# A change to a kernel

A Trainium2 kernel in raw Bass for eight cores. Each change is traced through the code before it is run; then its result is given, and at the end why.

## The inputs

From the reference program:

~~~python
kernel_name = 'mk_recurrent_d1_jaxref_1024_2796e7'
def setup_inputs(seed: int = 0):
    np.random.seed(seed)
    _w = jnp.asarray
    def _L0_attn_setup():
        import jax, jax.numpy as jnp
        import numpy as np
        PALACE_N = 64
        PALACE_BLOCK = 8
        def _palace_base():
            pid = jnp.arange(PALACE_N) // PALACE_BLOCK
            intra = pid[:, None] == pid[None, :]
            return jnp.where(intra, 1.0, 0.5).astype(jnp.float32)
        def _get_mask(T, inter_palace_weight):
            base = _palace_base()
            ii = jnp.arange(T) % PALACE_N
            base_T = base[ii[:, None], ii[None, :]]
            intra = (base_T == 1.0).astype(jnp.float32)
            inter = (base_T < 1.0).astype(jnp.float32)
            return intra + jax.nn.sigmoid(inter_palace_weight) * inter
        key = jax.random.key(seed)
        ks = jax.random.split(key, 5)
        B, T, D = (4, 2048, 1024)
        x = jax.random.normal(ks[0], (B, T, D), dtype=jnp.float32)
        s = 1.0 / np.sqrt(D)
        Wq = jax.random.normal(ks[1], (D, D), dtype=jnp.float32) * s
        Wk = jax.random.normal(ks[2], (D, D), dtype=jnp.float32) * s
        Wv = jax.random.normal(ks[3], (D, D), dtype=jnp.float32) * s
        inter_palace_weight = jnp.float32(0.1)
        return {'x': x, 'Wq': Wq, 'Wk': Wk, 'Wv': Wv, 'inter_palace_weight': inter_palace_weight}
    _L0_attn_in = _L0_attn_setup()
    def _L0_ffn_setup():
        import jax, jax.numpy as jnp
        import numpy as np
        EPS = 1e-05
        def _quantize(W):
            gamma = jnp.mean(jnp.abs(W))
            return jnp.clip(jnp.round(W / (gamma + EPS)), -1.0, 1.0)
        key = jax.random.key(seed)
        k_x, k_w1, k_b1, k_w2, k_b2 = jax.random.split(key, 5)
        n_embd = 1024
        d_ff = 4 * n_embd
        B, S = (4, 4096)
        bound1 = 1.0 / np.sqrt(n_embd)
        bound2 = 1.0 / np.sqrt(d_ff)
        x = jax.random.normal(k_x, (B, S, n_embd), dtype=jnp.float32)
        W1 = jax.random.uniform(k_w1, (d_ff, n_embd), jnp.float32, -bound1, bound1)
        b1 = jax.random.uniform(k_b1, (d_ff,), jnp.float32, -bound1, bound1)
        W2 = jax.random.uniform(k_w2, (n_embd, d_ff), jnp.float32, -bound2, bound2)
        b2 = jax.random.uniform(k_b2, (n_embd,), jnp.float32, -bound2, bound2)
        return {'x': x, 'W1': W1, 'b1': b1, 'W2': W2, 'b2': b2}
    _L0_ffn_in = _L0_ffn_setup()
    _d = {
        "L0_attn_x": _L0_attn_in["x"],
        "L0_attn_Wq": _L0_attn_in["Wq"],
        "L0_attn_Wk": _L0_attn_in["Wk"],
        "L0_attn_Wv": _L0_attn_in["Wv"],
        "L0_attn_inter_palace_weight": _L0_attn_in["inter_palace_weight"],
        "L0_ffn_W1": _L0_ffn_in["W1"],
        "L0_ffn_b1": _L0_ffn_in["b1"],
        "L0_ffn_W2": _L0_ffn_in["W2"],
        "L0_ffn_b2": _L0_ffn_in["b2"],
    }
    _x0 = _d["L0_attn_x"]
    _d["L0_attn_x"] = jax.random.normal(jax.random.fold_in(jax.random.key(seed), 1), (8, 2048, 1024), dtype=_x0.dtype)
    del _x0
    return _d
~~~

## The kernel

This version passes the check below.

~~~python
import contextlib
import numpy as np
import concourse.bass as bass
import concourse.mybir as mybir
from concourse.bass_utils import run_bass_kernel_spmd
F32 = mybir.dt.float32
BF16 = mybir.dt.bfloat16
AF = mybir.ActivationFunctionType
ALU = mybir.AluOpType
AX = mybir.AxisListType
T, D, F = 2048, 1024, 4096
H, HD = 16, 64
HP = H // 2
DC = D // 128
KC = T // 128
TS = T // 512
NQ = 4
FCQ = F // NQ // 128
NITP = HP * TS
NGR = NITP * KC // 2
NGAM = F * D // (128 * 2048)
ARENA = 206816
XR = 4
PR = 4
QR = 4
SR = 3
GR = 3
ER = 8
PRE = [("K", 0, 0), ("Q", 0), ("K", 0, 1), ("K", 0, 2), ("K", 0, 3)]
FFN = []
for _q in range(NQ):
    FFN += [("F1", _q, fc, ts) for fc in range(FCQ) for ts in range(TS)]
    FFN += [("F2", _q, dc, ts) for dc in range(DC) for ts in range(TS)]
F_OF = {u: i for i, u in enumerate(FFN)}
THR_SLOT = (30, 58)
FFN_FROM = 32
def build_slots():
    slot = [None] * NGR
    for i in range(1, NITP):
        slot[8 * i - 3] = ("Q", i)
    for hp in range(1, HP):
        for ts, back in enumerate((16, 13, 10, 7)):
            slot[32 * hp - back] = ("K", hp, ts)
    for k in range(2):
        assert slot[THR_SLOT[k]] is None
        slot[THR_SLOT[k]] = ("THR", k)
    free = [g for g in range(NGR) if slot[g] is None]
    vs = [("V", tc) for tc in range(KC)]
    fs = list(FFN)
    for g in free:
        if vs:
            slot[g] = vs.pop(0)
        elif g >= FFN_FROM:
            slot[g] = fs.pop(0)
    return slot, fs
SLOT, TAIL = build_slots()
UNITS = PRE + [u for u in SLOT if u is not None] + TAIL
NPRE = len(PRE)
NATT = len(UNITS) - len(TAIL)
U_OF = {u: i for i, u in enumerate(UNITS)}
LASTF2 = [("F2", NQ - 1, dc, ts) for dc in range(DC) for ts in range(TS)]
BANK = [6 + i % 2 if i < NATT else (i - NATT) % 8 for i in range(len(UNITS))]
ON_ACT = {u for u in TAIL if u[0] == "F1"} | set(LASTF2)
EV_AT = {}
_n = [0, 0]
for _u in UNITS:
    _n[_u in ON_ACT] += 1
    EV_AT[_u] = _n[_u in ON_ACT]
GAM_AT = {}
for _i in range(NGAM):
    GAM_AT.setdefault(4 + (3 * _i) // 2, []).append(_i)
for _i in range(NGAM):
    GAM_AT.setdefault(29 + (7 * _i) // 4, []).append(NGAM + _i)
THR_EV = {THR_SLOT[0] + 1: 0, THR_SLOT[1] + 1: 1}
NQZ = len(FFN) // 4
def quant_after(f):
    return f // 4 + 2 if f % 4 == 1 and f // 4 + 2 < NQZ else None
STAGE = []
for _g in range(NGR + 1):
    STAGE += [("gam", i) for i in GAM_AT.get(_g, [])]
    if THR_EV.get(_g) == 0:
        STAGE += [("qz", 0), ("qz", 1)]
    if _g >= 1 and SLOT[_g - 1] in F_OF:
        if quant_after(F_OF[SLOT[_g - 1]]) is not None:
            STAGE.append(("qz", quant_after(F_OF[SLOT[_g - 1]])))
for _u in TAIL:
    if quant_after(F_OF[_u]) is not None:
        STAGE.append(("qz", quant_after(F_OF[_u])))
assert len(STAGE) == 2 * NGAM + NQZ
def perm_for(t):
    pid = (np.arange(t) % 64) // 8
    return np.argsort(pid, kind="stable")
def build_nc():
    nc = bass.Bass("TRN2", target_bir_lowering=False)
    xP = nc.dram_tensor("xP", [T, D], F32, kind="ExternalInput").ap()
    xT = nc.dram_tensor("xT", [D, T], F32, kind="ExternalInput").ap()
    wqd = nc.dram_tensor("wqb", [HP * 128, DC * 128], F32, kind="ExternalInput").ap()
    wkd = nc.dram_tensor("wkb", [HP * 128, DC * 128], F32, kind="ExternalInput").ap()
    wvd = nc.dram_tensor("wvb", [2 * 128, DC * 512], F32, kind="ExternalInput").ap()
    w1d = nc.dram_tensor("w1b", [F, D], F32, kind="ExternalInput").ap()
    w2d = nc.dram_tensor("w2b", [F, D], F32, kind="ExternalInput").ap()
    b1d = nc.dram_tensor("b1r", [128, F // 128], F32, kind="ExternalInput").ap()
    b2d = nc.dram_tensor("b2r", [128, DC], F32, kind="ExternalInput").ap()
    ipwd = nc.dram_tensor("ipw", [128, 1], F32, kind="ExternalInput").ap()
    idd = nc.dram_tensor("ident", [128, 128], BF16, kind="ExternalInput").ap()
    outT = nc.dram_tensor("outT", [D, T], F32, kind="ExternalOutput").ap()
    arena = nc.alloc_sbuf_tensor("arena", [128, ARENA], mybir.dt.uint8).ap()
    def at(off, cols, dtype):
        return arena[0:128, off:off + cols * (2 if dtype == BF16 else 4)].bitcast(dtype)
    vt = at(2 * T, HP * KC * 192, BF16)
    s_of = [at(0 if p == 0 else 2 * T + 2 * KC * 192 * (p - 1), T, BF16) for p in range(HP)]
    o = 2 * T + 2 * HP * KC * 192
    o_xn = o
    xn = at(o, DC * T, BF16)
    o += 2 * DC * T
    o_att = o
    qb = [at(o + 2048 * i, 1024, BF16) for i in range(2)]
    o += 4096
    kb = [at(o + 2 * T * i, T, BF16) for i in range(2)]
    o += 4 * T
    pt = [at(o + 2048 * i, 1024, BF16) for i in range(PR)]
    o += 2048 * PR
    wq = at(o, 1024, BF16)
    wk = at(o + 2048, 1024, BF16)
    o += 4096
    un = [at(o + 1024 * i, 512, BF16) for i in range(2)]
    lnd = at(o + 2048, 512, F32)
    rcp = at(o + 4096, 512, BF16)
    o += 5120
    xr = [at(o_xn + 2048 * i, 512, F32) for i in range(ER)]
    ot = [at(o_att + 2048 * i, 512, F32) for i in range(ER)]
    cb = at(o_att + 2048 * ER, 512, F32)
    gb = [at(o_att + 2048 * ER + 2048 + 1024 * i, 512, BF16) for i in range(2)]
    assert o_att + 2048 * ER + 4096 <= o
    o_y = o
    y = at(o, DC * T, BF16)
    o += 2 * DC * T
    o_h = o
    h = at(o, FCQ * T, BF16)
    o += 2 * FCQ * T
    gam = [at(o_y + 8192 * i, 2048, F32) for i in range(GR)]
    wv = [at(o_h + 20480, DC * 512, BF16), at(o_y + 8192 * GR, DC * 512, BF16)]
    xs = [at(o_h + 4096 * i, 1024, F32) for i in range(XR)]
    xh = [at(o_h + 16384 + 2048 * i, 1024, BF16) for i in range(2)]
    stg = [at(o + 4096 * i, 1024, F32) for i in range(SR)]
    o += 4096 * SR
    wz = [at(o + 2048 * i, 1024, BF16) for i in range(QR)]
    o += 2048 * QR
    lt = at(o, 1024, BF16)
    o += 2048
    ident = at(o, 128, BF16)
    o += 256
    b1r = at(o, F // 128, F32)
    o += 128
    b2r = at(o, DC, F32)
    o += 32
    gred = at(o, 2 * NGAM, F32)
    o += 128
    gsum = [at(o + 32 * i, 1, F32) for i in range(2)]
    thr = [at(o + 64 + 32 * i, 1, F32) for i in range(2)]
    thrn = [at(o + 128 + 32 * i, 1, F32) for i in range(2)]
    o += 192
    onesf = at(o, 128, F32)
    o += 512
    ipwt, sge, sgp, sig, epsT = [at(o + 32 * i, 1, F32) for i in range(5)]
    o += 160
    bst = [at(o + 64 * i, 12, F32) for i in range(2)]
    o += 128
    bmv = [at(o + 32 * i, 2, F32) for i in range(2)]
    lnv = [at(o + 64 + 32 * i, 1, F32) for i in range(2)]
    rsd = [at(o + 128 + 32 * i, 1, F32) for i in range(2)]
    o += 192
    biasm4 = at(o, 1, F32)
    o += 32
    assert o <= ARENA, o
    PS = nc.alloc_psum_tensor("PS", [128, 4096], F32).ap()
    PSh = PS.bitcast(BF16)
    def bank(i):
        return PS[:, 512 * i:512 * (i + 1)]
    def v_a(hp, kc):
        return vt[:, 192 * (hp * KC + kc):192 * (hp * KC + kc) + 128]
    def v_b(hp, kc):
        return vt[:, 192 * (hp * KC + kc) + 64:192 * (hp * KC + kc) + 192]
    def v_heads(half, kc):
        return vt.rearrange("p (h k a c) -> p h k a c", h=HP, k=KC, a=3)[:, 4 * half:4 * half + 4, kc, 0:3:2, :]
    es = contextlib.ExitStack()
    def sem(name):
        return es.enter_context(nc.semaphore(name))
    d_id, d_b1, d_b2, d_ipw = sem("d_id"), sem("d_b1"), sem("d_b2"), sem("d_ipw")
    d_x = [sem(f"d_x{i}") for i in range(XR)]
    d_wv = [sem(f"d_wv{i}") for i in range(2)]
    d_wq, d_wk = sem("d_wq"), sem("d_wk")
    d_gam = [sem(f"d_gam{i}") for i in range(GR)]
    d_stg = [sem(f"d_stg{i}") for i in range(SR)]
    d_xr = [sem(f"d_xr{i}") for i in range(ER)]
    d_out = [sem(f"d_out{i}") for i in range(ER)]
    p_tr, p_v, p_u, p_s, p_pv = sem("p_tr"), sem("p_v"), sem("p_u"), sem("p_s"), sem("p_pv")
    a_sg, a_lnv, a_rs, a_xn, a_v = sem("a_sg"), sem("a_lnv"), sem("a_rs"), sem("a_xn"), sem("a_v")
    a_exp, a_ln, a_rc, a_u = sem("a_exp"), sem("a_ln"), sem("a_rc"), sem("a_u")
    v_c, v_sg, v_st, v_mv, v_xh = sem("v_c"), sem("v_sg"), sem("v_st"), sem("v_mv"), sem("v_xh")
    v_u, v_n, v_s = sem("v_u"), sem("v_n"), sem("v_s")
    v_gam, v_gs, v_thr, v_lt, v_qz = sem("v_gam"), sem("v_gs"), sem("v_thr"), sem("v_lt"), sem("v_qz")
    v_cb, v_o = sem("v_cb"), sem("v_o")
    def wait_out_of_psum(e, units):
        on_v = [EV_AT[u] for u in units if u not in ON_ACT]
        on_a = [EV_AT[u] for u in units if u in ON_ACT]
        if on_v:
            e.wait_ge(v_u, max(on_v))
        if on_a:
            e.wait_ge(a_u, max(on_a))
    def sync_program(e):
        e.dma_start(out=xs[0][:], in_=xP[0:128, :]).then_inc(d_x[0], 16)
        e.dma_start(out=ident[:], in_=idd[:]).then_inc(d_id, 16)
        e.dma_start(out=ipwt[:], in_=ipwd[:]).then_inc(d_ipw, 16)
        e.dma_start(out=b1r[:], in_=b1d[:]).then_inc(d_b1, 16)
        e.dma_start(out=b2r[:], in_=b2d[:]).then_inc(d_b2, 16)
        for tc in range(1, KC):
            if tc >= XR:
                e.wait_ge(v_xh, tc - XR + 1)
            e.dma_start(out=xs[tc % XR][:], in_=xP[tc * 128:(tc + 1) * 128, :]).then_inc(d_x[tc % XR], 16)
        for kind, i in STAGE:
            if kind == "gam":
                src = (w1d if i < NGAM else w2d)[256 * (i % NGAM):256 * (i % NGAM + 1), :]
                if i >= GR:
                    e.wait_ge(v_gam, i - GR + 1)
                e.dma_start(out=gam[i % GR][:], in_=src.rearrange("(b p) n -> p b n", p=128)
                            ).then_inc(d_gam[i % GR], 16)
            else:
                qi, j = i // 16, i % 16
                row = (qi * 8 + j % 8) * 128
                if i >= SR:
                    e.wait_ge(v_qz, i - SR + 1)
                e.dma_start(out=stg[i % SR][:], in_=(w1d if j < 8 else w2d)[row:row + 128, :]
                            ).then_inc(d_stg[i % SR], 16)
    def gpsimd_program(e):
        e.dma_start(out=wv[0][:], in_=wvd[0:128, :]).then_inc(d_wv[0], 16)
        e.dma_start(out=wk[:], in_=wkd[0:128, :]).then_inc(d_wk, 16)
        e.dma_start(out=wq[:], in_=wqd[0:128, :]).then_inc(d_wq, 16)
        e.wait_ge(v_xh, KC - 4)
        e.dma_start(out=wv[1][:], in_=wvd[128:256, :]).then_inc(d_wv[1], 16)
        for hp in range(1, HP):
            e.wait_ge(p_u, U_OF[("K", hp - 1, TS - 1)] + 1)
            e.dma_start(out=wk[:], in_=wkd[hp * 128:(hp + 1) * 128, :]).then_inc(d_wk, 16)
            e.wait_ge(p_u, U_OF[("Q", hp * TS - 1)] + 1)
            e.dma_start(out=wq[:], in_=wqd[hp * 128:(hp + 1) * 128, :]).then_inc(d_wq, 16)
        e.wait_ge(v_s, NITP)
        e.wait_ge(p_u, U_OF[("F1", NQ - 1, FCQ - 1, TS - 1)] + 1)
        for i in range(len(LASTF2) + ER):
            if i >= ER:
                n = i - ER
                dc, ts = LASTF2[n][2], LASTF2[n][3]
                e.wait_ge(v_o, n + 1)
                e.dma_start(out=outT[dc * 128:(dc + 1) * 128, ts * 512:(ts + 1) * 512],
                            in_=ot[n % ER][:]).then_inc(d_out[n % ER], 16)
            if i < len(LASTF2):
                dc, ts = LASTF2[i][2], LASTF2[i][3]
                e.dma_start(out=xr[i % ER][:], in_=xT[dc * 128:(dc + 1) * 128, ts * 512:(ts + 1) * 512]
                            ).then_inc(d_xr[i % ER], 16)
        for i in range(ER):
            e.wait_ge(d_out[i], 16 * (len(LASTF2) // ER))
    def tensor_program(e):
        def unit(u):
            i = U_OF[u]
            out = bank(BANK[i])
            before = [j for j in range(i) if BANK[j] == BANK[i]]
            if before:
                wait_out_of_psum(e, [UNITS[before[-1]]])
            if u[0] == "K":
                hp, ts = u[1], u[2]
                if ts == 0:
                    e.wait_ge(d_wk, 16 * (hp + 1))
                for c in range(DC):
                    mm = e.matmul(out, wk[:, c * 128:(c + 1) * 128],
                                  xn[:, c * T + ts * 512:c * T + (ts + 1) * 512],
                                  start=(c == 0), stop=(c == DC - 1))
            elif u[0] == "Q":
                hp, ts = u[1] // TS, u[1] % TS
                if ts == 0:
                    e.wait_ge(d_wq, 16 * (hp + 1))
                for c in range(DC):
                    mm = e.matmul(out, wq[:, c * 128:(c + 1) * 128],
                                  xn[:, c * T + ts * 512:c * T + (ts + 1) * 512],
                                  start=(c == 0), stop=(c == DC - 1))
            elif u[0] == "V":
                tc = u[1]
                if tc == 0:
                    e.wait_ge(d_wv[1], 16)
                for c in range(DC):
                    mm = e.matmul(out, xn[:, c * T + tc * 128:c * T + (tc + 1) * 128],
                                  wv[1][:, c * 512:(c + 1) * 512],
                                  start=(c == 0), stop=(c == DC - 1))
            elif u[0] == "THR":
                e.wait_ge(v_gs, u[1] + 1)
                mm = e.matmul(out[:, 0:1], onesf[:], gsum[u[1]][:], start=True, stop=True)
            elif u[0] == "F1":
                n = F_OF[u] // 4
                ts = u[3]
                if ts == 0:
                    e.wait_ge(v_qz, n + 1)
                for c in range(DC):
                    mm = e.matmul(out, wz[n % QR][:, c * 128:(c + 1) * 128],
                                  xn[:, c * T + ts * 512:c * T + (ts + 1) * 512],
                                  start=(c == 0), stop=(c == DC - 1))
            else:
                n = F_OF[u] // 4
                qi, dc, ts = u[1], u[2], u[3]
                last = qi == NQ - 1
                if ts == 0:
                    e.wait_ge(v_qz, n + 1)
                if dc == 0:
                    wait_out_of_psum(e, [("F1", qi, fc, ts) for fc in range(FCQ)])
                if last:
                    wait_out_of_psum(e, [("F2", qi - 1, dc, ts)])
                    e.matmul(out, ident[:], y[:, dc * T + ts * 512:dc * T + (ts + 1) * 512],
                             start=True, stop=False)
                for c in range(FCQ):
                    mm = e.matmul(out, wz[n % QR][:, c * 128:(c + 1) * 128],
                                  h[:, c * T + ts * 512:c * T + (ts + 1) * 512],
                                  start=(c == 0 and not last), stop=(c == FCQ - 1))
            mm.then_inc(p_u, 1)
        def transposes(tc):
            e.wait_ge(v_xh, tc + 1)
            if tc >= 2:
                e.wait_ge(a_xn, tc - 1)
            for c in range(DC):
                mm = e.transpose(PSh[:, 1024 * (tc % 2) + 128 * c:1024 * (tc % 2) + 128 * (c + 1)],
                                 xh[tc % 2][:, c * 128:(c + 1) * 128], ident[:])
            mm.then_inc(p_tr, 1)
        def v_first(tc):
            e.wait_ge(a_xn, tc + 1)
            if tc >= 2:
                e.wait_ge(a_v, tc - 1)
            for c in range(DC):
                mm = e.matmul(bank(2 + tc % 2), xn[:, c * T + tc * 128:c * T + (tc + 1) * 128],
                              wv[0][:, c * 512:(c + 1) * 512], start=(c == 0), stop=(c == DC - 1))
            mm.then_inc(p_v, 1)
        e.wait_ge(d_id, 16)
        for tc in range(KC):
            transposes(tc)
            if tc == 1:
                e.wait_ge(d_wv[0], 16)
            if tc >= 1:
                v_first(tc - 1)
            if tc >= 4 and tc % 4 == 0:
                unit(("K", 0, tc // 4 - 1))
                if tc == 4:
                    unit(("Q", 0))
        v_first(KC - 1)
        unit(("K", 0, TS - 1))
        def scores(g):
            itp, j = g // 8, g % 8
            hp, qs = itp // TS, itp % TS
            if g == 0:
                e.wait_ge(a_xn, KC)
                e.wait_ge(a_v, KC)
            if j == 0:
                wait_out_of_psum(e, [("Q", itp)])
            if j % 2 == 0 and qs == 0:
                wait_out_of_psum(e, [("K", hp, j // 2)])
            q0, q1 = 256, 768
            step = None
            if j // 2 == qs:
                q0, step = (0, 512) if j % 2 == 0 else (256, 512)
            for kc in (2 * j, 2 * j + 1):
                gi = itp * KC + kc
                b = 2 * (kc % 2)
                if gi >= 2:
                    e.wait_ge(a_exp, gi - 1)
                for hh in range(2):
                    rows = slice(64 * hh, 64 * hh + 64)
                    if step is None:
                        rhs = qb[itp % 2][rows, q0:q1]
                    else:
                        rhs = qb[itp % 2].rearrange("p (b s c) -> p b s c", b=2, s=2)[rows, :, q0 // 256, :]
                    mm = e.matmul(bank(b + hh), kb[hp % 2][rows, kc * 128:(kc + 1) * 128], rhs,
                                  start=True, stop=True, tile_position=(64 * hh, 0))
                mm.then_inc(p_s, 1)
        def pv(g):
            itp, j = g // 8, g % 8
            hp = itp // TS
            if j == 0 and itp >= 1:
                e.wait_ge(v_n, 2 * itp)
                e.wait_ge(a_ln, 2 * itp)
            if g == HP // 2 * TS * 8:
                wait_out_of_psum(e, [("V", tc) for tc in range(KC)])
            for kc in (2 * j, 2 * j + 1):
                gi = itp * KC + kc
                e.wait_ge(a_exp, gi + 1)
                e.matmul(bank(4), v_a(hp, kc), pt[gi % PR][:, 0:512], start=(kc == 0), stop=(kc == KC - 1))
                e.matmul(bank(5), v_b(hp, kc), pt[gi % PR][:, 512:1024], start=(kc == 0),
                         stop=(kc == KC - 1)).then_inc(p_pv, 1)
        e.wait_ge(v_c, 4)
        for g in range(NGR):
            scores(g)
            if g >= 1:
                pv(g - 1)
            if SLOT[g] is not None:
                unit(SLOT[g])
        pv(NGR - 1)
        for n, u in enumerate(TAIL):
            if n == 0:
                e.wait_ge(a_exp, NITP * KC)
            if n == 4:
                e.wait_ge(v_n, 2 * NITP)
                e.wait_ge(a_ln, 2 * NITP)
            unit(u)
    def scalar_program(e):
        e.wait_ge(d_ipw, 16)
        e.activation(out=sge[:], in_=ipwt[:], func=AF.Exp, scale=-1.0).then_inc(a_sg, 1)
        def to_xn(tc):
            e.wait_ge(p_tr, tc + 1)
            e.activation(out=xn.rearrange("p (c t) -> p c t", c=DC)[:, :, tc * 128:(tc + 1) * 128],
                         in_=PSh[:, 1024 * (tc % 2):1024 * (tc % 2 + 1)].rearrange("p (c t) -> p c t", c=DC),
                         func=AF.Copy).then_inc(a_xn, 1)
        def to_vt(tc):
            e.wait_ge(p_v, tc + 1)
            e.activation(out=v_heads(0, tc), in_=bank(2 + tc % 2).rearrange("p (h a c) -> p h a c", h=4, a=2),
                         func=AF.Copy).then_inc(a_v, 1)
        e.wait_ge(v_c, 2)
        for tc in range(KC):
            e.wait_ge(v_mv, tc + 1)
            e.activation(out=lnv[tc % 2][:], in_=bmv[tc % 2][:, 1:2], func=AF.Ln,
                         bias=epsT[:, 0:1]).then_inc(a_lnv, 1)
            e.wait_ge(a_lnv, tc + 1)
            if tc >= 2:
                e.wait_ge(v_xh, tc - 1)
            e.activation(out=rsd[tc % 2][:], in_=lnv[tc % 2][:], func=AF.Exp, scale=-0.5).then_inc(a_rs, 1)
            if tc >= 1:
                to_xn(tc - 1)
            if tc >= 2:
                to_vt(tc - 2)
        to_xn(KC - 1)
        to_vt(KC - 2)
        to_vt(KC - 1)
        def exps(gi):
            b = 1024 * (gi % 2)
            e.wait_ge(p_s, gi + 1)
            if gi >= PR:
                e.wait_ge(p_pv, gi - PR + 1)
            e.activation(out=pt[gi % PR][:], in_=PS[:, b:b + 1024], func=AF.Exp,
                         scale=0.125, bias=biasm4[:, 0:1]).then_inc(a_exp, 1)
        def ln_den(itp):
            e.wait_ge(p_pv, (itp + 1) * KC)
            e.activation(out=lnd[0:64, :], in_=bank(4)[64:128, :], func=AF.Ln).then_inc(a_ln, 1)
            e.activation(out=lnd[64:128, :], in_=bank(5)[0:64, :], func=AF.Ln).then_inc(a_ln, 1)
        def recip(itp):
            e.wait_ge(a_ln, 2 * itp + 2)
            if itp >= 1:
                e.wait_ge(v_s, itp)
            e.activation(out=rcp[:], in_=lnd[:], func=AF.Exp, scale=-1.0).then_inc(a_rc, 1)
        for g in range(NGR):
            exps(2 * g)
            if g >= 8 and g % 8 == 0:
                ln_den(g // 8 - 1)
            exps(2 * g + 1)
            if g >= 8 and g % 8 == 1:
                recip(g // 8 - 1)
        ln_den(NITP - 1)
        recip(NITP - 1)
        e.wait_ge(d_b1, 16)
        for u in TAIL:
            if u[0] == "F1":
                qi, fc, ts = u[1], u[2], u[3]
                e.wait_ge(p_u, U_OF[u] + 1)
                e.activation(out=h[:, fc * T + ts * 512:fc * T + (ts + 1) * 512], in_=bank(BANK[U_OF[u]]),
                             func=AF.Relu, bias=b1r[:, qi * FCQ + fc:qi * FCQ + fc + 1]).then_inc(a_u, 1)
            elif u in ON_ACT:
                n = LASTF2.index(u)
                e.wait_ge(p_u, U_OF[u] + 1)
                if n >= 2:
                    e.wait_ge(v_cb, n - 1)
                else:
                    e.wait_ge(v_s, NITP)
                e.activation(out=gb[n % 2][:], in_=bank(BANK[U_OF[u]]), func=AF.Silu).then_inc(a_u, 1)
    def vector_program(e):
        e.memset(epsT[:], 1e-5).then_inc(v_c, 1)
        e.memset(biasm4[:], -4.0).then_inc(v_c, 1)
        e.memset(vt.rearrange("p (h a c) -> p h a c", a=3, c=64)[:, :, 1, :], 1.0).then_inc(v_c, 1)
        e.memset(onesf[:], 1.0).then_inc(v_c, 1)
        def stats(tc):
            e.wait_ge(d_x[tc % XR], 16 * (tc // XR + 1))
            for i in range(2):
                e.bn_stats(out=bst[tc % 2][:, 6 * i:6 * i + 6],
                           in_=xs[tc % XR][:, 512 * i:512 * i + 512]).then_inc(v_st, 1)
            e.wait_ge(v_st, 2 * tc + 2)
            if tc >= 2:
                e.wait_ge(a_lnv, tc - 1)
            e.bn_aggr(out=bmv[tc % 2][:], in_=bst[tc % 2][:]).then_inc(v_mv, 1)
        def normalise(tc):
            e.wait_ge(a_rs, tc + 1)
            e.wait_ge(v_mv, tc + 1)
            if tc >= 2:
                e.wait_ge(p_tr, tc - 1)
            e.tensor_scalar(out=xh[tc % 2][:], in0=xs[tc % XR][:], scalar1=bmv[tc % 2][:, 0:1],
                            scalar2=rsd[tc % 2][:, 0:1], op0=ALU.subtract, op1=ALU.mult).then_inc(v_xh, 1)
        def out_of_psum(u):
            i = U_OF[u]
            src = bank(BANK[i])
            e.wait_ge(p_u, i + 1)
            if u[0] == "K":
                hp, ts = u[1], u[2]
                if hp >= 2:
                    e.wait_ge(p_s, (hp - 1) * TS * KC)
                e.tensor_copy(out=kb[hp % 2][:, ts * 512:(ts + 1) * 512], in_=src).then_inc(v_u, 1)
            elif u[0] == "Q":
                itp = u[1]
                if itp == 0:
                    e.wait_ge(v_sg, 2)
                if itp >= 2:
                    e.wait_ge(p_s, (itp - 1) * KC)
                e.tensor_single_scalar(out=qb[itp % 2][:, 256:768], in_=src, scalar=sig[:, 0:1], op=ALU.mult)
                e.tensor_copy(out=qb[itp % 2].rearrange("p (a c) -> p a c", a=4)[:, 0:4:3, :],
                              in_=src.rearrange("p (a c) -> p a c", a=2)).then_inc(v_u, 1)
            elif u[0] == "V":
                e.tensor_copy(out=v_heads(1, u[1]), in_=src.rearrange("p (h a c) -> p h a c", h=4, a=2)).then_inc(v_u, 1)
            elif u[0] == "THR":
                k = u[1]
                e.tensor_scalar(out=thr[k][:], in0=src[:, 0:1], scalar1=0.5 / (D * F), scalar2=0.5e-5,
                                op0=ALU.mult, op1=ALU.add).then_inc(v_u, 1)
                e.wait_ge(v_u, EV_AT[u])
                e.tensor_single_scalar(out=thrn[k][:], in_=thr[k][:], scalar=-1.0, op=ALU.mult).then_inc(v_thr, 1)
            elif u[0] == "F1":
                qi, fc, ts = u[1], u[2], u[3]
                if F_OF[u] == 0:
                    e.wait_ge(d_b1, 16)
                e.tensor_scalar(out=h[:, fc * T + ts * 512:fc * T + (ts + 1) * 512], in0=src,
                                scalar1=b1r[:, qi * FCQ + fc:qi * FCQ + fc + 1], scalar2=0.0,
                                op0=ALU.add, op1=ALU.max).then_inc(v_u, 1)
            else:
                qi, dc, ts = u[1], u[2], u[3]
                yt = y[:, dc * T + ts * 512:dc * T + (ts + 1) * 512]
                if qi == 0:
                    if (dc, ts) == (0, 0):
                        e.wait_ge(d_b2, 16)
                    e.tensor_single_scalar(out=yt, in_=src, scalar=b2r[:, dc:dc + 1], op=ALU.add).then_inc(v_u, 1)
                else:
                    e.wait_ge(v_u, EV_AT[("F2", qi - 1, dc, ts)])
                    e.tensor_tensor(out=yt, in0=yt, in1=src, op=ALU.add).then_inc(v_u, 1)
        def absolute_sum(i):
            e.wait_ge(d_gam[i % GR], 16 * (i // GR + 1))
            e.tensor_reduce(out=gred[:, i:i + 1], in_=gam[i % GR][:], axis=AX.X, op=ALU.add,
                            apply_absolute_value=True).then_inc(v_gam, 1)
            if i % NGAM == NGAM - 1:
                k = i // NGAM
                e.wait_ge(v_gam, i + 1)
                e.tensor_reduce(out=gsum[k][:], in_=gred[:, k * NGAM:(k + 1) * NGAM], axis=AX.X,
                                op=ALU.add).then_inc(v_gs, 1)
        def quantise(n):
            k = n // 8 % 2
            e.wait_ge(v_thr, k + 1)
            e.wait_ge(d_stg[n % SR], 16 * (n // SR + 1))
            if n >= 1:
                e.wait_ge(v_qz, n)
            e.tensor_single_scalar(out=lt[:], in_=stg[n % SR][:], scalar=thrn[k][:, 0:1],
                                   op=ALU.is_lt).then_inc(v_lt, 1)
            e.wait_ge(v_lt, n + 1)
            if n >= QR:
                e.wait_ge(p_u, U_OF[FFN[4 * (n - QR) + 3]] + 1)
            e.scalar_tensor_tensor(out=wz[n % QR][:], in0=stg[n % SR][:], scalar=thr[k][:, 0:1], in1=lt[:],
                                   op0=ALU.is_gt, op1=ALU.subtract).then_inc(v_qz, 1)
        def numerators(itp):
            e.wait_ge(p_pv, (itp + 1) * KC)
            e.tensor_copy(out=un[itp % 2][0:64, :], in_=bank(4)[0:64, :]).then_inc(v_n, 1)
            e.tensor_copy(out=un[itp % 2][64:128, :], in_=bank(5)[64:128, :]).then_inc(v_n, 1)
        def attended(itp):
            hp, qs = itp // TS, itp % TS
            e.wait_ge(a_rc, itp + 1)
            e.wait_ge(v_n, 2 * itp + 2)
            e.tensor_tensor(out=s_of[hp][:, qs * 512:(qs + 1) * 512], in0=un[itp % 2][:],
                            in1=rcp[:], op=ALU.mult).then_inc(v_s, 1)
        def result(n):
            dc, ts = LASTF2[n][2], LASTF2[n][3]
            e.wait_ge(a_u, EV_AT[LASTF2[n]])
            if n == 0:
                e.wait_ge(v_s, NITP)
            if n >= 1:
                e.wait_ge(v_o, n)
            e.tensor_tensor(out=cb[:], in0=gb[n % 2][:], in1=s_of[dc][:, ts * 512:(ts + 1) * 512],
                            op=ALU.mult).then_inc(v_cb, 1)
            e.wait_ge(d_xr[n % ER], 16 * (n // ER + 1))
            if n >= ER:
                e.wait_ge(d_out[n % ER], 16 * (n // ER))
            e.wait_ge(v_cb, n + 1)
            e.tensor_tensor(out=ot[n % ER][:], in0=cb[:], in1=xr[n % ER][:], op=ALU.add).then_inc(v_o, 1)
        stats(0)
        for tc in range(KC):
            if tc + 1 < KC:
                stats(tc + 1)
            normalise(tc)
            if tc == 0:
                e.wait_ge(a_sg, 1)
                e.tensor_single_scalar(out=sgp[:], in_=sge[:], scalar=1.0, op=ALU.add).then_inc(v_sg, 1)
                e.wait_ge(v_sg, 1)
                e.reciprocal(out=sig[:], in_=sgp[:]).then_inc(v_sg, 1)
            if tc >= 6 and tc % 4 == 2:
                out_of_psum(("K", 0, tc // 4 - 1))
                if tc == 6:
                    out_of_psum(("Q", 0))
        out_of_psum(("K", 0, TS - 1))
        for g in range(NGR + 1):
            done = SLOT[g - 1] if g >= 1 else None
            if done is not None:
                out_of_psum(done)
            if g >= 8 and g % 8 == 0:
                numerators(g // 8 - 1)
            if g >= 8 and g % 8 == 2:
                attended(g // 8 - 1)
            for i in GAM_AT.get(g, []):
                absolute_sum(i)
            if THR_EV.get(g) == 0:
                quantise(0)
                quantise(1)
            if done in F_OF and quant_after(F_OF[done]) is not None:
                quantise(quant_after(F_OF[done]))
        attended(NITP - 1)
        for u in TAIL:
            if u not in ON_ACT:
                out_of_psum(u)
            elif u[0] == "F2":
                result(LASTF2.index(u))
            if quant_after(F_OF[u]) is not None:
                quantise(quant_after(F_OF[u]))
    with nc.Block() as block:
        block.tensor(tensor_program)
        block.scalar(scalar_program)
        block.vector(vector_program)
        block.sync(sync_program)
        block.gpsimd(gpsimd_program)
    es.close()
    return nc
def _blocks(wT, rows, cols):
    k, n = wT.shape[0] // rows, wT.shape[1] // cols
    return np.ascontiguousarray(wT.reshape(k, rows, n, cols).transpose(2, 1, 0, 3)).reshape(n * rows, k * cols)
def _prep_inputs(x, Wq, Wk, Wv, ipw, W1, b1, W2, b2):
    import ml_dtypes
    perm = perm_for(T)
    wqb = _blocks(np.asarray(Wq, dtype=np.float32).T, 128, 128)
    wkb = _blocks(np.asarray(Wk, dtype=np.float32).T, 128, 128)
    wvb = _blocks(np.asarray(Wv, dtype=np.float32).T, 128, 512)
    w1b = _blocks(np.asarray(W1, dtype=np.float32).T, 128, 128)
    w2T = np.asarray(W2, dtype=np.float32).T
    w2b = np.concatenate([_blocks(w2T[q * (F // NQ):(q + 1) * (F // NQ)], 128, 128) for q in range(NQ)])
    b1r = np.ascontiguousarray(np.asarray(b1, dtype=np.float32).reshape(F // 128, 128).T)
    b2r = np.ascontiguousarray(np.asarray(b2, dtype=np.float32).reshape(D // 128, 128).T)
    ipw_ = np.full((128, 1), np.asarray(ipw, dtype=np.float32).reshape(()), dtype=np.float32)
    ident = np.eye(128, dtype=ml_dtypes.bfloat16)
    x = np.asarray(x, dtype=np.float32)
    in_maps = []
    for c in range(x.shape[0]):
        xP = np.ascontiguousarray(x[c][perm])
        in_maps.append({"xP": xP, "xT": np.ascontiguousarray(xP.T), "wqb": wqb, "wkb": wkb, "wvb": wvb,
                        "w1b": w1b, "w2b": w2b, "b1r": b1r, "b2r": b2r, "ipw": ipw_, "ident": ident})
    return in_maps, perm
def kernel(L0_attn_x, L0_attn_Wq, L0_attn_Wk, L0_attn_Wv, L0_attn_inter_palace_weight,
           L0_ffn_W1, L0_ffn_b1, L0_ffn_W2, L0_ffn_b2):
    in_maps, perm = _prep_inputs(L0_attn_x, L0_attn_Wq, L0_attn_Wk, L0_attn_Wv,
                                 L0_attn_inter_palace_weight, L0_ffn_W1, L0_ffn_b1,
                                 L0_ffn_W2, L0_ffn_b2)
    nc = build_nc()
    B = len(in_maps)
    res = run_bass_kernel_spmd(nc, in_maps, core_ids=list(range(B)))
    out = np.empty((B, T, D), dtype=np.float32)
    for c in range(B):
        out[c][perm] = np.asarray(res.results[c]["outT"]).T
    return out
~~~

## The check

Each version is built for the chip and then run in the instruction-level simulator with its race detector on. The run must end, and the outputs must be finite and agree with the reference within bounds. A version can fail by a data race, a semaphore race, a deadlock, NaN or inf, wrong values, a read of memory that it has not written, or a refusal by the build. The simulator fills memory that was never written with NaN and refuses most reads of bytes that still belong to an earlier tile. The race detector takes semaphore waits and drains, with what follows from them, as order. Queue order serves between TensorE's matmuls and transposes, except in the row-tile case below; on another engine it does not order a compute instruction's write after an earlier compute instruction's read, whatever the distance. It also counts as data races, when nothing orders them, two engines on one PSUM bank and 32-partition quadrant, reads included; two matmuls from different row tiles of one tiling mode into one bank and quadrant; and two Pool instructions in which different Q7 cores both read or both write the same 16 partitions, the cores being counted from each operand's start partition. A wait on an engine's compute instruction covers its earlier compute instructions. Most reads of SBUF or PSUM bytes last written under another tensor's name are refused, padding included.

## Change 1, to the kernel above

~~~diff
--- before.py
+++ after.py
@@ -129,9 +129,9 @@
     o += 5120
     xr = [at(o_xn + 2048 * i, 512, F32) for i in range(ER)]
     ot = [at(o_att + 2048 * i, 512, F32) for i in range(ER)]
-    cb = at(o_att + 2048 * ER, 512, F32)
-    gb = [at(o_att + 2048 * ER + 2048 + 1024 * i, 512, BF16) for i in range(2)]
-    assert o_att + 2048 * ER + 4096 <= o
+    cb = [at(o_att + 2048 * (ER + i), 512, F32) for i in range(3)]
+    gb = [at(o_att + 2048 * (ER + 3) + 1024 * i, 512, BF16) for i in range(2)]
+    assert o_att + 2048 * (ER + 4) <= o
     o_y = o
     y = at(o, DC * T, BF16)
     o += 2 * DC * T
@@ -201,6 +201,7 @@
     v_u, v_n, v_s = sem("v_u"), sem("v_n"), sem("v_s")
     v_gam, v_gs, v_thr, v_lt, v_qz = sem("v_gam"), sem("v_gs"), sem("v_thr"), sem("v_lt"), sem("v_qz")
     v_cb, v_o = sem("v_cb"), sem("v_o")
+    g_one = sem("g_one")
     def wait_out_of_psum(e, units):
         on_v = [EV_AT[u] for u in units if u not in ON_ACT]
         on_a = [EV_AT[u] for u in units if u in ON_ACT]
@@ -209,15 +210,16 @@
         if on_a:
             e.wait_ge(a_u, max(on_a))
     def sync_program(e):
-        e.dma_start(out=xs[0][:], in_=xP[0:128, :]).then_inc(d_x[0], 16)
-        e.dma_start(out=ident[:], in_=idd[:]).then_inc(d_id, 16)
-        e.dma_start(out=ipwt[:], in_=ipwd[:]).then_inc(d_ipw, 16)
-        e.dma_start(out=b1r[:], in_=b1d[:]).then_inc(d_b1, 16)
-        e.dma_start(out=b2r[:], in_=b2d[:]).then_inc(d_b2, 16)
-        for tc in range(1, KC):
+        for tc in range(KC):
             if tc >= XR:
                 e.wait_ge(v_xh, tc - XR + 1)
             e.dma_start(out=xs[tc % XR][:], in_=xP[tc * 128:(tc + 1) * 128, :]).then_inc(d_x[tc % XR], 16)
+            if tc == 0:
+                e.dma_start(out=ident[:], in_=idd[:]).then_inc(d_id, 16)
+            if tc == XR - 1:
+                e.dma_start(out=ipwt[:], in_=ipwd[:]).then_inc(d_ipw, 16)
+                e.dma_start(out=b1r[:], in_=b1d[:]).then_inc(d_b1, 16)
+                e.dma_start(out=b2r[:], in_=b2d[:]).then_inc(d_b2, 16)
         for kind, i in STAGE:
             if kind == "gam":
                 src = (w1d if i < NGAM else w2d)[256 * (i % NGAM):256 * (i % NGAM + 1), :]
@@ -233,6 +235,8 @@
                 e.dma_start(out=stg[i % SR][:], in_=(w1d if j < 8 else w2d)[row:row + 128, :]
                             ).then_inc(d_stg[i % SR], 16)
     def gpsimd_program(e):
+        e.memset(vt.rearrange("p (h a c) -> p h a c", a=3, c=64)[:, :, 1, :], 1.0).then_inc(g_one, 1)
+        e.wait_ge(d_x[0], 16)
         e.dma_start(out=wv[0][:], in_=wvd[0:128, :]).then_inc(d_wv[0], 16)
         e.dma_start(out=wk[:], in_=wkd[0:128, :]).then_inc(d_wk, 16)
         e.dma_start(out=wq[:], in_=wqd[0:128, :]).then_inc(d_wq, 16)
@@ -243,21 +247,13 @@
             e.dma_start(out=wk[:], in_=wkd[hp * 128:(hp + 1) * 128, :]).then_inc(d_wk, 16)
             e.wait_ge(p_u, U_OF[("Q", hp * TS - 1)] + 1)
             e.dma_start(out=wq[:], in_=wqd[hp * 128:(hp + 1) * 128, :]).then_inc(d_wq, 16)
-        e.wait_ge(v_s, NITP)
         e.wait_ge(p_u, U_OF[("F1", NQ - 1, FCQ - 1, TS - 1)] + 1)
-        for i in range(len(LASTF2) + ER):
+        for i, u in enumerate(LASTF2):
+            dc, ts = u[2], u[3]
             if i >= ER:
-                n = i - ER
-                dc, ts = LASTF2[n][2], LASTF2[n][3]
-                e.wait_ge(v_o, n + 1)
-                e.dma_start(out=outT[dc * 128:(dc + 1) * 128, ts * 512:(ts + 1) * 512],
-                            in_=ot[n % ER][:]).then_inc(d_out[n % ER], 16)
-            if i < len(LASTF2):
-                dc, ts = LASTF2[i][2], LASTF2[i][3]
-                e.dma_start(out=xr[i % ER][:], in_=xT[dc * 128:(dc + 1) * 128, ts * 512:(ts + 1) * 512]
-                            ).then_inc(d_xr[i % ER], 16)
-        for i in range(ER):
-            e.wait_ge(d_out[i], 16 * (len(LASTF2) // ER))
+                e.wait_ge(v_o, i - ER + 1)
+            e.dma_start(out=xr[i % ER][:], in_=xT[dc * 128:(dc + 1) * 128, ts * 512:(ts + 1) * 512]
+                        ).then_inc(d_xr[i % ER], 16)
     def tensor_program(e):
         def unit(u):
             i = U_OF[u]
@@ -389,7 +385,8 @@
                 e.matmul(bank(4), v_a(hp, kc), pt[gi % PR][:, 0:512], start=(kc == 0), stop=(kc == KC - 1))
                 e.matmul(bank(5), v_b(hp, kc), pt[gi % PR][:, 512:1024], start=(kc == 0),
                          stop=(kc == KC - 1)).then_inc(p_pv, 1)
-        e.wait_ge(v_c, 4)
+        e.wait_ge(v_c, 3)
+        e.wait_ge(g_one, 1)
         for g in range(NGR):
             scores(g)
             if g >= 1:
@@ -405,8 +402,6 @@
                 e.wait_ge(a_ln, 2 * NITP)
             unit(u)
     def scalar_program(e):
-        e.wait_ge(d_ipw, 16)
-        e.activation(out=sge[:], in_=ipwt[:], func=AF.Exp, scale=-1.0).then_inc(a_sg, 1)
         def to_xn(tc):
             e.wait_ge(p_tr, tc + 1)
             e.activation(out=xn.rearrange("p (c t) -> p c t", c=DC)[:, :, tc * 128:(tc + 1) * 128],
@@ -429,6 +424,9 @@
                 to_xn(tc - 1)
             if tc >= 2:
                 to_vt(tc - 2)
+            if tc == XR:
+                e.wait_ge(d_ipw, 16)
+                e.activation(out=sge[:], in_=ipwt[:], func=AF.Exp, scale=-1.0).then_inc(a_sg, 1)
         to_xn(KC - 1)
         to_vt(KC - 2)
         to_vt(KC - 1)
@@ -457,6 +455,11 @@
                 recip(g // 8 - 1)
         ln_den(NITP - 1)
         recip(NITP - 1)
+        def send(n):
+            dc, ts = LASTF2[n][2], LASTF2[n][3]
+            e.wait_ge(v_o, n + 1)
+            e.dma_start(out=outT[dc * 128:(dc + 1) * 128, ts * 512:(ts + 1) * 512],
+                        in_=ot[n % ER][:]).then_inc(d_out[n % ER], 16)
         e.wait_ge(d_b1, 16)
         for u in TAIL:
             if u[0] == "F1":
@@ -472,10 +475,15 @@
                 else:
                     e.wait_ge(v_s, NITP)
                 e.activation(out=gb[n % 2][:], in_=bank(BANK[U_OF[u]]), func=AF.Silu).then_inc(a_u, 1)
+                if n >= 3:
+                    send(n - 3)
+        for n in range(len(LASTF2) - 3, len(LASTF2)):
+            send(n)
+        for i in range(ER):
+            e.wait_ge(d_out[i], 16 * (len(LASTF2) // ER))
     def vector_program(e):
         e.memset(epsT[:], 1e-5).then_inc(v_c, 1)
         e.memset(biasm4[:], -4.0).then_inc(v_c, 1)
-        e.memset(vt.rearrange("p (h a c) -> p h a c", a=3, c=64)[:, :, 1, :], 1.0).then_inc(v_c, 1)
         e.memset(onesf[:], 1.0).then_inc(v_c, 1)
         def stats(tc):
             e.wait_ge(d_x[tc % XR], 16 * (tc // XR + 1))
@@ -568,26 +576,27 @@
             e.wait_ge(v_n, 2 * itp + 2)
             e.tensor_tensor(out=s_of[hp][:, qs * 512:(qs + 1) * 512], in0=un[itp % 2][:],
                             in1=rcp[:], op=ALU.mult).then_inc(v_s, 1)
-        def result(n):
+        def product(n):
             dc, ts = LASTF2[n][2], LASTF2[n][3]
             e.wait_ge(a_u, EV_AT[LASTF2[n]])
             if n == 0:
                 e.wait_ge(v_s, NITP)
-            if n >= 1:
-                e.wait_ge(v_o, n)
-            e.tensor_tensor(out=cb[:], in0=gb[n % 2][:], in1=s_of[dc][:, ts * 512:(ts + 1) * 512],
+            if n >= 3:
+                e.wait_ge(v_o, n - 2)
+            e.tensor_tensor(out=cb[n % 3][:], in0=gb[n % 2][:], in1=s_of[dc][:, ts * 512:(ts + 1) * 512],
                             op=ALU.mult).then_inc(v_cb, 1)
+        def result(n):
             e.wait_ge(d_xr[n % ER], 16 * (n // ER + 1))
             if n >= ER:
                 e.wait_ge(d_out[n % ER], 16 * (n // ER))
             e.wait_ge(v_cb, n + 1)
-            e.tensor_tensor(out=ot[n % ER][:], in0=cb[:], in1=xr[n % ER][:], op=ALU.add).then_inc(v_o, 1)
+            e.tensor_tensor(out=ot[n % ER][:], in0=cb[n % 3][:], in1=xr[n % ER][:], op=ALU.add).then_inc(v_o, 1)
         stats(0)
         for tc in range(KC):
             if tc + 1 < KC:
                 stats(tc + 1)
             normalise(tc)
-            if tc == 0:
+            if tc == XR + 1:
                 e.wait_ge(a_sg, 1)
                 e.tensor_single_scalar(out=sgp[:], in_=sge[:], scalar=1.0, op=ALU.add).then_inc(v_sg, 1)
                 e.wait_ge(v_sg, 1)
@@ -617,9 +626,13 @@
             if u not in ON_ACT:
                 out_of_psum(u)
             elif u[0] == "F2":
-                result(LASTF2.index(u))
+                n = LASTF2.index(u)
+                product(n)
+                if n >= 1:
+                    result(n - 1)
             if quant_after(F_OF[u]) is not None:
                 quantise(quant_after(F_OF[u]))
+        result(len(LASTF2) - 1)
     with nc.Block() as block:
         block.tensor(tensor_program)
         block.scalar(scalar_program)
~~~

### Trace

1. Hunks in order.
   - Layout: `cb` becomes three 2048-byte slots at o_att+16384, 18432 and 20480. `gb` moves to o_att+22528 and 23552.
   - New semaphore `g_one`.
   - sync: same loads, with ipw, b1 and b2 issued after xs[3].
   - gpsimd: the memset of vt's ones columns, then a wait on d_x[0] >= 16. The wait on v_s, the output DMAs and the final d_out waits leave it.
   - tensor: `v_c` 3 plus `g_one` 1.
   - scalar: the sigmoid Exp moves to tc == XR. `send` (output DMA) and the final d_out waits arrive.
   - vector: the vt memset leaves. `result` splits into `product` and `result`, the latter one unit behind. The sigmoid steps move to tc == XR+1.

2. Layout. From o_att: qb 0-4096, kb 4096-12288, pt 12288-20480, wq 20480-22528, wk 22528-24576, un 24576-26624, lnd 26624-28672, rcp 28672-29696. The new end is 2048*12 = 24576, so the assert holds and un is untouched. The total `o` does not change. cb[0] and cb[1] lie on pt[2] and pt[3], cb[2] on wq, gb[0] and gb[1] on wk. All are views of `arena`, so the tensor name stays the same.

3. Can gb or cb be written while wq or wk is in use? The last wk and wq DMAs (hp = 7) are awaited by PE through `d_wk` and `d_wq`, and the K and Q matmuls precede every LASTF2 unit. Scalar writes gb[0] after `e.wait_ge(p_u, U_OF[u] + 1)`, which covers all earlier matmuls. Vector writes cb after `e.wait_ge(a_u, EV_AT[LASTF2[n]])`, which follows that wait. pt's reads by PE and writes by scalar are covered the same way, as are qb, kb and pt[0:2] under ot. Closed.

4. vt's ones. Readers are `v_a` and `v_b` in pv, after `e.wait_ge(g_one, 1)`. v_c now has three increments (epsT, biasm4, onesf). PE waits for 3, which covers onesf, and scalar's 2 still covers epsT and biasm4.
   - Does the Pool memset overlap scalar's `to_vt` writes, which are no longer ordered after it? The memset takes columns 64-127 of each 192, while `v_heads` takes a = 0 and 2, columns 0-63 and 128-191. The bytes are disjoint.
   - Vector's s_of[1] write over vt of hp 0 does overlap. It follows numerators' `p_pv` wait, and PE passed g_one before any pv. V-unit copies wait on p_u of matmuls issued after g_one.
   - The operand is SBUF bf16, [128, 128, 64], legal for GpSimd. It is the only Pool compute instruction, so no pair of Pool instructions exists.

5. `e.wait_ge(d_x[0], 16)` on gpsimd. d_x[0] also receives +16 from tc = 4, 8 and 12. Can 16 be met by a mixture? The Trainium skill's DMA page warns of two in-flight DMAs sharing a semaphore. The tc = 4 DMA is issued after v_xh >= 1, and normalise(0) follows stats(0), which waited for d_x[0] >= 16. All 16 increments of tc = 0 therefore precede any of tc = 4, and the value 16 has one meaning. The tc = 4 increment is not ordered after Pool's wait, but the later increments only raise a value already at threshold, and nothing clears the semaphore. It closes by that argument, with a little doubt about how strictly a DMA semaphore is judged. Sync issues xs[0] with no wait, so there is no hang.

6. Sigmoid. Scalar at tc = 4: Ln(4), Exp(4), to_xn(3), to_vt(2), wait d_ipw, Exp into sge. to_xn(3) needs transposes(3), hence v_xh 4. to_vt(2) needs v_first(2), issued at PE's tc = 3. Neither needs vector's tc = 5 step. Vector at tc = 5: stats(6) needs a_lnv 5 (Ln(4)), normalise(5) needs a_rs 6, then a_sg 1, already issued ahead of scalar's tc = 5. sig is complete as v_sg 2, awaited by `out_of_psum(("Q", 0))` at tc = 6. In order.

7. Did vector's early sigmoid waits protect a neighbour? bn_stats(tc+1) overwrites bst read by bn_aggr(tc-1), and normalise(tc-1)'s `v_mv` wait at tc covers that. bn_aggr(tc+1) overwrites bmv read by normalise(tc-1), and its own v_st wait is for bn_stats issued after that read. Nothing leaned on them.

8. Input loads of the residual. xr occupies 16384 bytes of xn. The DMAs wait for p_u of the last F1, and every K, Q, V and F1 reader of xn is earlier on PE. v_s concerns s_of, un and rcp, none of which overlaps xr. For i = 8: `v_o` >= 1 means result(0) has read xr[0]. For i = 31: v_o >= 24 means result(23) is done. Vector waits d_xr[0] >= 32 for n = 8. Each reload follows vector's previous wait on that slot. Closed.

9. cb and gb rotation.
   - product(3) writes cb[0] after v_o >= 1, i.e. result(0) has read it. product(31) writes cb[1] after v_o >= 29, i.e. result(28), slot 28%3 = 1.
   - result(n) waits v_cb n+1, already reached by product(n).
   - Silu n writes gb[n%2] after v_cb >= n-1, i.e. product(n-2) has read it. For n = 0 and 1 there is no earlier product.
   - Vector calls result(0..30) in the loop and result(31) after it: 32 results.

10. Does the three-way chain deadlock? Scalar at n = 3: Silu(3) needs v_cb 2, then send(0) needs v_o 1. result(0) runs after product(1), which needs only Silu(1). In general send(n-3) needs result(n-3), which follows product(n-2) and Silu(n-2), both earlier. result(8) needs d_out[0] >= 16 from send(0), issued after Silu(3), while result(8) itself follows product(9) and Silu(9). At n = 31, send(28) needs result(28), behind product(29). Then sends 29, 30 and 31 follow: result(31) follows product(31) and needs d_out of send(23), issued after Silu(26). No cycle.

11. PE coupling. Quantise 58 follows product(1) and result(0), which need Silu(1) and xr[0] only. PE first needs index 58 at f = 232, LASTF2 number 8. Quantise 63 follows n = 21 (f = 245) and is needed at f = 252. The bank wait for LASTF2 n is on unit n-8's evacuation. Scalar may at that time wait for result(n-11) or so, which needs nothing newer from PE.

12. Output DMAs. They are issued from scalar, fp32 to fp32, with no cast or transpose, which fits HWDGE by the Trainium skill's DMA page. The ot read waits on v_o n+1. ot reuse for n >= 8 waits on d_out[n%8] at 16*(n//8), exactly the sends so far on that slot. The next send waits for v_o n+1, after vector's wait. The final waits are 16*4 = 64 on each of eight slots, matching 32 sends. Every output tile is still written once. The arithmetic is unchanged.

13. Weighing. No fault was found. The riskiest new memory accesses are gb and cb[2] on wk and wq, closed by scalar's `p_u` wait. The unordered Pool memset beside `to_vt` is closed by disjoint columns. The remaining doubt is Pool's wait on the reused d_x[0], whose threshold can only be met by one DMA. The forecast is a pass.

Verdict before the run: it passes the check (chance of passing: 86 in 100).

### Result

The version passed the check. It also gave the right result on a Trainium2 chip.

## Why change 1 passed

A near version deadlocked:

~~~text
DeadlockException: Deadlock detected!
simulate(): machine quiescent with 5 timeline(s) still parked — deadlock:
  Core 0: DVE waits for SP, SP waits for DVE.
  Core 0: DVE is stuck at I-10380 (EventSemaphore, just before kernel.py:589): d_out0 (Sem126) is 0 and must be >= 16. SP I-10790 (DMACopy, kernel.py:240) would add 16, but comes 3 instructions after I-10787, where SP is stuck; 3 more instructions would add to it.
  Core 0: SP is stuck at I-10787 (EventSemaphore, just before kernel.py:235): v_qz (Sem160) is 60 and must be >= 61. DVE I-10389 (TensorScalarPtr, kernel.py:563) would add 1, but comes 9 instructions after I-10380, where DVE is stuck; 3 more instructions would add to it.
[cut]
~~~

From that version to this one:

~~~diff
--- before.py
+++ after.py
@@ -235,11 +235,4 @@
                 e.dma_start(out=stg[i % SR][:], in_=(w1d if j < 8 else w2d)[row:row + 128, :]
                             ).then_inc(d_stg[i % SR], 16)
-        for i, u in enumerate(LASTF2):
-            dc, ts = u[2], u[3]
-            e.wait_ge(v_o, i + 1)
-            e.dma_start(out=outT[dc * 128:(dc + 1) * 128, ts * 512:(ts + 1) * 512],
-                        in_=ot[i % ER][:]).then_inc(d_out[i % ER], 16)
-        for i in range(ER):
-            e.wait_ge(d_out[i], 16 * (len(LASTF2) // ER))
     def gpsimd_program(e):
         e.memset(vt.rearrange("p (h a c) -> p h a c", a=3, c=64)[:, :, 1, :], 1.0).then_inc(g_one, 1)
@@ -463,4 +456,9 @@
         ln_den(NITP - 1)
         recip(NITP - 1)
+        def send(n):
+            dc, ts = LASTF2[n][2], LASTF2[n][3]
+            e.wait_ge(v_o, n + 1)
+            e.dma_start(out=outT[dc * 128:(dc + 1) * 128, ts * 512:(ts + 1) * 512],
+                        in_=ot[n % ER][:]).then_inc(d_out[n % ER], 16)
         e.wait_ge(d_b1, 16)
         for u in TAIL:
@@ -478,4 +476,10 @@
                     e.wait_ge(v_s, NITP)
                 e.activation(out=gb[n % 2][:], in_=bank(BANK[U_OF[u]]), func=AF.Silu).then_inc(a_u, 1)
+                if n >= 3:
+                    send(n - 3)
+        for n in range(len(LASTF2) - 3, len(LASTF2)):
+            send(n)
+        for i in range(ER):
+            e.wait_ge(d_out[i], 16 * (len(LASTF2) // ER))
     def vector_program(e):
         e.memset(epsT[:], 1e-5).then_inc(v_c, 1)
~~~

The easiest thing to break was the place of the output DMAs in a queue. `result(8)` waits for `d_out[0]` >= 16, so the store of result 0 must be issued by an engine that is not itself waiting for something DVE does after `result(8)`.

The near version put the stores on SP, behind every `STAGE` load. The last load, `("qz", 63)`, waits for `v_qz` >= 61, which is `quantise(60)`. `quant_after` gives 60 at f = 233, LASTF2 number 9, where DVE runs `product(9)`, `result(8)`, then `quantise(60)`. DVE waited for d_out0, and SP stood at v_qz 60 with the store still 3 instructions behind. The message states that cycle. The deciding rule, from the message and the code, is that an instruction behind an unmet wait on its queue is not issued.

In this version `if n >= 3: send(n - 3)` on ScalarE issues store 0 after Silu(3). That store needs `v_o` 1, from `result(0)`, which DVE runs after `product(1)`. SP is left with stage loads only: load 63 waits for `quantise(60)`, and nothing before that waits for load 63. Store n-3 always needs a result that follows `product(n-2)`, fed by an earlier Silu, so no wait points forward.

The trace in hindsight. Step 10 decided it: it placed `send(0)` after Silu(3), and `result(8)` behind product(9) and Silu(9), with every dependence pointing backwards. Recounted, quantise 58 at number 1, quantise 63 at f = 245 (number 21), `v_o` 24 for load 31 and 64 per output slot all hold. The trace did not follow SP's own `v_qz` waits on the `stg` loads, the other half of the near version's cycle; they close because load 63 needs only quantise(60), and nothing up to quantise(60) now waits for load 63 or for a store behind it on SP. The result settles step 5's doubt: the checker accepts Pool's wait on the reused `d_x[0]`. The chip run was right as well.

To carry over. When stores that free a ring of buffers move to another engine's queue, list every wait ahead of the first store there and check that none needs work the consumer does after its own wait for that store.
